# A change to a kernel

A Trainium2 kernel in Tile for eight cores. Each change is traced through the code before it is run; then its result is given, and at the end why.

## The inputs

From the reference program:

~~~python
kernel_name = 'mk_adaln_d1_jaxref_r8_c0a7a7'
~~~

The reference program's inputs, by name, type and shape, before any split over the cores:

~~~text
L0_attn_qkv: bfloat16 [4, 512, 256]
L0_attn_in_proj: bfloat16 [768, 256]
L0_attn_in_proj_bias: bfloat16 [768]
L0_attn_out_w: bfloat16 [256, 256]
L0_attn_out_b: bfloat16 [256]
L0_attn_alibi_slopes: bfloat16 [16]
L0_ffn_gate_w: bfloat16 [8, 256]
L0_ffn_w1: bfloat16 [704, 256]
L0_ffn_w3: bfloat16 [704, 256]
L0_ffn_w2: bfloat16 [256, 704]
L0_ffn_a1: bfloat16 [8, 16, 256]
L0_ffn_b1: bfloat16 [8, 704, 16]
L0_ffn_a3: bfloat16 [8, 16, 256]
L0_ffn_b3: bfloat16 [8, 704, 16]
L0_ffn_a2: bfloat16 [8, 16, 704]
L0_ffn_b2: bfloat16 [8, 256, 16]
L0_c: bfloat16 [4, 256]
L0_wmod: bfloat16 [256, 1536]
~~~

## The kernel

This version passes the check below.

~~~python
import ml_dtypes
import numpy as np
from concourse import bass, mybir
F = mybir.dt.float32
B = mybir.dt.bfloat16
U = mybir.dt.uint32
ALU = mybir.AluOpType
AF = mybir.ActivationFunctionType
NEG = -1.0e30
NWARM = 13
W1, W2, W4, W5, W6 = 2, 2, 2, 15, 8
def input_shard_spec():
    return {
        "L0_attn_qkv": (("core_a", "core_b"), None, None),
        "L0_c": (("core_a", "core_b"), None),
    }
def _bf(a):
    return np.ascontiguousarray(a).astype(ml_dtypes.bfloat16)
def _tables():
    i = np.arange(128)
    kq = np.zeros((2, 36, 768), np.float32)
    aug = np.zeros((36, 2, 16, 32), np.float32)
    order = ((0, 1, 3, 2), (1, 0, 2, 3))
    for h in range(2):
        kq[h, 0, :] = 1.0
        for s in range(4):
            kq[h, 32, s * 128 : s * 128 + 128] = 128 * order[h][s]
            kq[h, 33, s * 128 : s * 128 + 128] = i
            if s % 2 == 0:
                q0 = 512 + s * 64
                kq[h, 32, q0 : q0 + 128] = 128 * order[h][s]
                kq[h, 33, q0 : q0 + 128] = i
        kq[h, 34, 512:640] = 1.0
        kq[h, 35, 512:768] = 1.0
        if h == 0:
            kq[h, 34, 128:256] = NEG
        else:
            kq[h, 35, 384:512] = NEG
    aug[32, 0, :, 18] = -1.0
    aug[33, 0, :, 19] = -1.0
    aug[32, 1, :, 16] = 1.0
    aug[33, 1, :, 17] = 1.0
    aug[34, :, :, 20] = 1.0
    aug[35, :, :, 21] = 1.0
    eidx = np.broadcast_to((np.arange(128) // 16).astype(np.float32)[None, :], (128, 128))
    ones_eo = np.zeros((128, 2, 32), np.float32)
    ones_eo[:, 0, :16] = 1.0
    ones_eo[:, 1, 16:] = 1.0
    sel = np.zeros((128, 2, 128), np.float32)
    hi = np.float32(_bf(np.float32(1e-10)))
    for p in range(2):
        sel[16 * p :: 32, p, :] = hi
        sel[16 * p + 1 :: 32, p, :] = np.float32(1e-10) - hi
    tab = np.concatenate([eidx, ones_eo.reshape(128, 64), sel.reshape(128, 256)], axis=1)
    return _bf(kq), _bf(aug.reshape(36, 1024)), _bf(tab)
def kernel(tc, ins, outs):
    with tc.sbuf_pool(name="sb", bufs=1) as sb, tc.sbuf_pool(name="wk", bufs=2) as wk, tc.psum_pool(
        name="ps", bufs=1
    ) as ps:
        with tc.manual_schedule():
            _body(tc, ins, outs, sb, wk, ps)
def _body(tc, ins, outs, sb, wk, ps):
    nc = tc.nc
    out = outs[0]
    x = ins["L0_attn_qkv"]
    in_proj = ins["L0_attn_in_proj"]
    pbias = ins["L0_attn_in_proj_bias"]
    out_w = ins["L0_attn_out_w"]
    out_b = ins["L0_attn_out_b"]
    slopes = ins["L0_attn_alibi_slopes"]
    gate_w = ins["L0_ffn_gate_w"]
    w1, w3, w2 = ins["L0_ffn_w1"], ins["L0_ffn_w3"], ins["L0_ffn_w2"]
    a1, b1 = ins["L0_ffn_a1"], ins["L0_ffn_b1"]
    a3, b3 = ins["L0_ffn_a3"], ins["L0_ffn_b3"]
    a2, b2 = ins["L0_ffn_a2"], ins["L0_ffn_b2"]
    cin, wmod = ins["L0_c"], ins["L0_wmod"]
    kq_np, aug_np, tab_np = _tables()
    kq_d = nc.inline_tensor(kq_np, name="kq_tab")
    aug_d = nc.inline_tensor(aug_np, name="aug_tab")
    tab_d = nc.inline_tensor(tab_np, name="misc_tab")
    PE, ACT, DVE, POOL = nc.tensor, nc.scalar, nc.vector, nc.gpsimd
    nm = [0]
    def b2t(shape, dt=F):
        nm[0] += 1
        return ps.tile(shape, dt, name=f"pb{nm[0]}", tag="b2", bufs=3)
    def b1t(shape, dt=F):
        nm[0] += 1
        return ps.tile(shape, dt, name=f"pa{nm[0]}", tag="b1", bufs=2)
    def T(shape, name, dt=B):
        return sb.tile(shape, dt, name=name)
    def mm(o, lhsT, rhs, start, stop):
        PE.matmul(o, lhsT=lhsT, rhs=rhs, start=start, stop=stop, skip_group_check=True)
    xt = T([128, 4, 256], "xt")
    kq = T([128, 768], "kq")
    augt = T([128, 2, 16, 32], "augt")
    ipn = T([128, 6, 256], "ipn")
    wvT = T([128, 2, 256], "wvT")
    wp = T([128, 2, 2, 16, 32], "wp")
    vp = T([128, 4, 8, 96], "vp")
    zero = T([128, 512], "zero")
    epsc = T([128, 1], "epsc", F)
    ident = T([128, 128], "ident")
    identf = T([128, 128], "identf", F)
    caus = T([128, 128], "caus")
    DVE.memset(zero[:], 0.0)
    DVE.memset(epsc[:], 1e-5)
    DVE.memset(wp[:], 0.0)
    DVE.memset(vp[:], 0.0)
    hh = nc.sync.partition_id() % 2
    xv = x[0].rearrange("(a i) d -> a i d", i=128)
    for s, tix in enumerate((hh, 1 - hh, 3 - hh, 2 + hh)):
        nc.sync.dma_start(out=xt[:, s], in_=xv[bass.ds(tix, 1)][0])
    ACT.dma_start(out=ipn[:], in_=in_proj.rearrange("(b p) d -> p b d", p=128))
    c_col = T([128, 2], "c_col")
    ACT.dma_start(out=c_col[:], in_=cin[0].rearrange("(k p) -> p k", p=128))
    wm = T([128, 2, 1536], "wm")
    wmv = wmod.rearrange("(k p) n -> p k n", p=128)
    ACT.preload_act_table_set("natural_log_exp_and_others")
    ACT.dma_start(out=wm[:, :, 0:512], in_=wmv[:, :, 0:512])
    POOL.affine_select(
        out=ident[:], in_=zero[:, 0:128], compare_op=ALU.not_equal, fill=1.0, base=0,
        pattern=[[-1, 128]], channel_multiplier=1,
    )
    POOL.memset(augt[:], 0.0)
    POOL.memset(kq[:], 0.0)
    POOL.dma_start(out=augt[0:36].rearrange("p a b c -> p (a b c)"), in_=aug_d[:, :])
    prow = T([1, 768], "prow")
    srow = T([1, 16], "srow")
    orow = T([1, 256], "orow")
    POOL.dma_start(out=prow[:], in_=pbias[None, :])
    POOL.dma_start(out=srow[:], in_=slopes[None, :])
    vb = T([128, 256], "vb")
    POOL.dma_start(out=vb[:], in_=pbias[None, 512:768].to_broadcast([128, 256]))
    nc.sync.dma_start(out=kq[0:36, :], in_=kq_d[bass.ds(hh, 1)][0])
    POOL.affine_select(
        out=caus[:], in_=zero[:, 0:128], compare_op=ALU.is_ge, fill=NEG, base=0,
        pattern=[[1, 128]], channel_multiplier=-1,
    )
    tab = T([128, 448], "tab")
    nc.sync.dma_start(out=tab[:], in_=tab_d[:, :])
    nc.sync.dma_start(out=wm[:, :, 512:1536], in_=wmv[:, :, 512:1536])
    bn_ = {}
    for nme, bt in (("b1", b1), ("b3", b3)):
        bn_[nme] = T([64, 8, 11, 16], nme + "n")
        nc.sync.dma_start(out=bn_[nme][:], in_=bt.rearrange("e (p c) r -> p e c r", c=11))
    b2n = T([64, 8, 4, 16], "b2n")
    nc.sync.dma_start(out=b2n[:], in_=b2.rearrange("e (p c) r -> p e c r", c=4))
    gwn = T([8, 256], "gwn")
    nc.sync.dma_start(out=orow[:], in_=out_b[None, :])
    nc.sync.dma_start(out=gwn[:], in_=gate_w[:, :])
    owT = T([128, 2, 256], "owT")
    w1T = T([128, 2, 704], "w1T")
    w3T = T([128, 2, 704], "w3T")
    a1T = T([128, 2, 128], "a1T")
    a3T = T([128, 2, 128], "a3T")
    w2T = T([128, 6, 256], "w2T")
    a2T = T([128, 6, 128], "a2T")
    FS = [min(f * 128, 576) for f in range(6)]
    for c in range(2):
        nc.sync.dma_start(out=owT[:, c, :], in_=out_w[:, c * 128 : (c + 1) * 128], transpose=True)
    for c in range(2):
        nc.sync.dma_start(out=w1T[:, c, :], in_=w1[:, c * 128 : (c + 1) * 128], transpose=True)
        nc.sync.dma_start(out=w3T[:, c, :], in_=w3[:, c * 128 : (c + 1) * 128], transpose=True)
    for c in range(2):
        for a, aT in ((a1, a1T), (a3, a3T)):
            nc.sync.dma_start(
                out=aT[:, c, :], in_=a.rearrange("e r d -> (e r) d")[:, c * 128 : (c + 1) * 128], transpose=True
            )
    for f, f0 in enumerate(FS):
        nc.sync.dma_start(out=w2T[:, f, :], in_=w2[:, f0 : f0 + 128], transpose=True)
        nc.sync.dma_start(
            out=a2T[:, f, :], in_=a2.rearrange("e r f -> (e r) f")[:, f0 : f0 + 128], transpose=True
        )
    av_ = augt[0:1].rearrange("p s (par a) x -> p s par a x", par=2)
    for s, c0 in ((0, 16), (1, 18)):
        for k in range(2):
            POOL.tensor_scalar(
                av_[:, s, :, :, c0 + k], srow[:].rearrange("p (a par) -> p par a", par=2), 4.0, None, ALU.mult
            )
    for s in range(2):
        POOL.tensor_copy(
            av_[:, s, :, :, 0:16],
            prow[:, s * 256 : s * 256 + 256].rearrange("p (a par d) -> p par a d", par=2, d=16),
        )
    def warm(n, w=512):
        wu = b2t([128, 512])
        for _ in range(n):
            mm(wu[:, 0:w], zero[:, 0:128], zero[:, 0:w], True, True)
    warm(NWARM)
    en = T([128, 2], "en", F)
    rs = T([128, 2], "rs", F)
    sc = T([128, 2], "sc")
    scb = T([128, 2, 128], "scb")
    st = T([128, 4, 6], "st", F)
    mv = T([128, 4, 2], "mv", F)
    lnv = T([128, 4], "lnv", F)
    rstd = T([128, 4], "rstd", F)
    xn = T([128, 4, 256], "xn")
    modc = T([128, 8], "modc", F)
    def mod_cols(dst0, m0):
        p = b1t([128, 4])
        for m in range(2):
            for c in range(2):
                for k in range(2):
                    o = (m0 + m) * 256 + c * 128
                    mm(p[:, m * 2 + c : m * 2 + c + 1], wm[:, k, o : o + 128], sc[:, k : k + 1], k == 0, k == 1)
        DVE.tensor_copy(modc[:, dst0 : dst0 + 2], p[:, 0:2])
        DVE.tensor_scalar(modc[:, dst0 + 2 : dst0 + 4], p[:, 2:4], 1.0, None, ALU.add)
    def stats(k):
        DVE.bn_stats(st[:, k, :], xt[:, k, :])
        DVE.bn_aggr(mv[:, k, :], st[:, k, :])
    def rstds(k0):
        ACT.activation(lnv[:, k0 : k0 + 2], mv[:, k0 : k0 + 2, 1], AF.Ln, bias=epsc[:])
        ACT.activation(rstd[:, k0 : k0 + 2], lnv[:, k0 : k0 + 2], AF.Exp, scale=-0.5)
    def xnorm(k):
        DVE.tensor_scalar(xn[:, k, :], xt[:, k, :], mv[:, k, 0:1], rstd[:, k : k + 1], ALU.subtract, ALU.mult)
    pw = b1t([128, 2, 512], B)
    for c in range(2):
        for b_ in range(4):
            PE.transpose(pw[:, c, b_ * 128 : b_ * 128 + 128], ipn[:, b_, c * 128 : c * 128 + 128], ident[:])
    pv = b1t([128, 2, 256], B)
    for c in range(2):
        for b_ in range(2):
            PE.transpose(pv[:, c, b_ * 128 : b_ * 128 + 128], ipn[:, 4 + b_, c * 128 : c * 128 + 128], ident[:])
    def wpcopy(eng, c, s_):
        eng(
            wp[:, c, s_].rearrange("p (par a) x -> p par a x", par=2)[:, :, :, 0:16],
            pw[:, c, s_ * 256 : s_ * 256 + 256].rearrange("p (a par d) -> p par a d", par=2, d=16),
        )
    ACT.activation(en[:], c_col[:], AF.Exp, scale=-1.0)
    stats(0)
    stats(1)
    rstds(0)
    DVE.tensor_scalar(en[:], en[:], 1.0, None, ALU.add)
    stats(2)
    DVE.reciprocal(rs[:], en[:])
    stats(3)
    rstds(2)
    DVE.tensor_tensor(out=sc[:], in0=rs[:], in1=c_col[:], op=ALU.mult)
    xnorm(0)
    xnorm(1)
    for s_ in (1, 0):
        wpcopy(ACT.copy, 0, s_)
        wpcopy(ACT.copy, 1, s_)
    xnorm(2)
    xnorm(3)
    ACT.copy(wvT[:], pv[:])
    kqT = T([128, 4, 768], "kqT")
    kT, qT = kqT[:, :, 0:512], kqT[:, :, 512:768]
    hT = T([128, 2, 512], "hT")
    hq = hT[:].rearrange("p c (t o i) -> p c t o i", t=2, o=2)
    GO = [0, 1, 2, 3]
    KQ = {}
    def kq_aug(g):
        KQ[g] = b2t([128, 2, 512])
        ws = slice(g * 4, g * 4 + 4)
        mm(KQ[g][:, 0], augt[:, 1, ws, :].rearrange("p a x -> p (a x)"), kq[:, 0:512], True, False)
        mm(KQ[g][:, 1, 0:256], augt[:, 0, ws, :].rearrange("p a x -> p (a x)"), kq[:, 512:768], True, False)
    for g in (0, 2, 1):
        kq_aug(g)
    mod_cols(0, 0)
    pT = [b1t([128, 512], B) for _ in range(2)]
    for k in range(4):
        for c in range(2):
            PE.transpose(pT[c][:, k * 128 : (k + 1) * 128], xn[:, k, c * 128 : (c + 1) * 128], ident[:])
    DVE.tensor_scalar(hT[:, 0, :], pT[0][:], modc[:, 2:3], modc[:, 0:1], ALU.mult, ALU.add)
    ACT.activation(hT[:, 1, :], pT[1][:], AF.Identity, scale=modc[:, 3:4], bias=modc[:, 1:2])
    def kqv(gi, g):
        ws = slice(g * 4, g * 4 + 4)
        p, p2 = KQ[g][:, 0], KQ[g][:, 1, 0:256]
        for c in range(2):
            mm(p, wp[:, c, 1, ws, :].rearrange("p a x -> p (a x)"), hT[:, c, :], False, c == 1)
        for c in range(2):
            mm(p2, wp[:, c, 0, ws, :].rearrange("p a x -> p (a x)"), hq[:, c, :, 0, :], False, c == 1)
        (ACT.copy if gi % 2 == 0 else DVE.tensor_copy)(
            kqT[:, g, :], KQ[g][:].rearrange("p a x -> p (a x)")[:, 0:768]
        )
    def vproj(t):
        p3 = b1t([128, 256])
        for c in range(2):
            mm(p3[:], hT[:, c, t * 128 : (t + 1) * 128], wvT[:, c, :], c == 0, c == 1)
        DVE.tensor_tensor(
            out=vp[:, t].rearrange("p a (two y) -> p a two y", y=48)[:, :, :, 0:16],
            in0=p3[:].rearrange("p (a two y) -> p a two y", two=2, y=16),
            in1=vb[:].rearrange("p (a two y) -> p a two y", two=2, y=16), op=ALU.add,
        )
    kqv(0, 0)
    kqv(1, 2)
    kq_aug(3)
    kqv(2, 1)
    kqv(3, 3)
    attT = T([128, 2, 256], "attT")
    hold = {}
    zsb = T([128, 2, 256], "zsb")
    def score(dst, u, e, par, kb, qs, start):
        G, jj = u
        j = 2 * jj + e
        mm(
            dst, kT[32 * j : 32 * j + 32, par * 2 + G, kb * 128 : (kb + 1) * 128],
            qT[32 * j : 32 * j + 32, par * 2 + G, qs], start, False,
        )
    def score_a(u, par):
        if par == 0:
            EA = wk.tile([128, 2, 2, 2, 256], B, name=f"EA{u[0]}{u[1]}", tag="EA", bufs=3)
            EC = wk.tile([128, 2, 2, 2, 128], B, name=f"EC{u[0]}{u[1]}", tag="EC", bufs=3)
            hold[u] = [EA, EC]
        A = b2t([128, 2, 2, 256])
        for kb in range(2):
            for e in range(2):
                score(A[:, e, kb, :], u, e, par, kb, slice(0, 256), kb == 0)
        for e in range(2):
            mm(A[:, e, 0, 0:128], ident[:], caus[:], False, True)
        ACT.activation(hold[u][0][:, par], A[:], AF.Exp, scale=0.25)
    def score_c(u):
        C = b2t([128, 2, 2, 2, 128])
        for par in range(2):
            for kb in range(2):
                for e in range(2):
                    score(C[:, e, par, kb, :], u, e, par, 2 + kb, slice(128, 256), par == 0 and kb == 0)
        for e in range(2):
            mm(C[:, e, :, 0, :], ident[:], caus[:].unsqueeze(1).to_broadcast([128, 2, 128]), False, True)
        return C
    def exp_c(u, C):
        ACT.activation(hold[u][1][:], C[:], AF.Exp, scale=0.25)
    def zsum(u):
        G, jj = u
        EA, EC = hold[u]
        for par in range(2):
            for kb in range(4):
                for e in range(2):
                    r = slice(64 * jj + 32 * e, 64 * jj + 32 * e + 32)
                    rhs = EA[:, par, e, kb, :] if kb < 2 else EC[:, e, par, kb - 2, :]
                    mm(
                        ZS[r, G, slice(0, 256) if kb < 2 else slice(128, 256)],
                        tab[:, 128 + 32 * par : 160 + 32 * par], rhs, G == 0 and par == 0 and kb == 0, False,
                    )
                    yield
    def zcopy(u):
        G, jj = u
        r = slice(64 * jj, 64 * jj + 64)
        ACT.copy(zsb[r, G, :], ZS[r, G, :])
    def zbc(u):
        G, jj = u
        p = b2t([128, 2, 2, 256])
        for par in range(2):
            for e in range(2):
                r = slice(64 * jj + 32 * e, 64 * jj + 32 * e + 32)
                mm(p[:, e, par, :], tab[r, 192 + 128 * par : 320 + 128 * par], zsb[r, G, :], par == 0, par == 1)
        cc = wk.tile([128, 2, 2, 256], B, name=f"cc{G}{jj}", tag="cc")
        (ACT.copy if u == U4[3] else DVE.tensor_copy)(cc[:], p[:])
        EA, EC = hold[G, jj]
        XA = wk.tile([128, 2, 2, 2, 256], B, name=f"XA{G}{jj}", tag="XA")
        XC = wk.tile([128, 2, 2, 2, 128], B, name=f"XC{G}{jj}", tag="XC")
        for par in range(2):
            DVE.tensor_tensor(
                out=XA[:, par], in0=EA[:, par], in1=cc[:, :, par, :].unsqueeze(2).to_broadcast([128, 2, 2, 256]),
                op=ALU.max,
            )
            DVE.tensor_tensor(
                out=XC[:, :, par], in0=EC[:, :, par],
                in1=cc[:, :, par, 128:256].unsqueeze(2).to_broadcast([128, 2, 2, 128]), op=ALU.max,
            )
        hold[G, jj] += [XA, XC, cc]
    def avs(u):
        G, jj = u
        EA, EC, XA, XC, cc = hold.pop((G, jj))
        for par in range(2):
            blk = slice(32 * par, 32 * par + 32)
            for kb in range(5):
                for e in range(2):
                    j = 2 * jj + e
                    r = slice(32 * j, 32 * j + 32)
                    if kb == 4:
                        mm(AV[r, G, 0:128], v23[:, G * 4 + j, blk], cc[:, e, par, 0:128], False, par == 1)
                        yield
                        continue
                    rx = XA[:, par, e, kb, :] if kb < 2 else XC[:, e, par, kb - 2, :]
                    mm(
                        AV[r, G, slice(0, 256) if kb < 2 else slice(128, 256)], vp[:, kb, G * 4 + j, blk], rx,
                        G == 0 and par == 0 and kb == 0, False,
                    )
                    yield
    def norm(G):
        lz = wk.tile([128, 256], F, name=f"lz{G}", tag="lz")
        rz = wk.tile([128, 256], F, name=f"rz{G}", tag="rz")
        ACT.activation(lz[:], ZS[:, G, :], AF.Ln)
        ACT.activation(rz[:], lz[:], AF.Exp, scale=-1.0)
        DVE.tensor_tensor(out=attT[:, G, :], in0=AV[:, G, :], in1=rz[:], op=ALU.mult)
    def run(*gens):
        gens = list(gens)
        while gens:
            for g_ in list(gens):
                for _ in range(2):
                    if next(g_, 0) == 0:
                        gens.remove(g_)
                        break
    U4 = [(0, 0), (1, 0), (0, 1), (1, 1)]
    score_a(U4[0], 0)
    score_a(U4[0], 1)
    warm(W1)
    vproj(0)
    vproj(1)
    Cn = score_c(U4[0])
    exp_c(U4[0], Cn)
    warm(W2)
    vproj(2)
    vproj(3)
    bT = {}
    bq = {}
    for nme in ("b1", "b3"):
        bq[nme] = T([64, 11, 8, 16], nme + "q")
        POOL.tensor_copy(bq[nme][:], bn_[nme][:].rearrange("p e c r -> p c e r"))
    b2q = T([64, 4, 8, 16], "b2q")
    POOL.tensor_copy(b2q[:], b2n[:].rearrange("p e c r -> p c e r"))
    v23 = T([128, 8, 96], "v23")
    POOL.tensor_tensor(out=v23[:], in0=vp[:, 2], in1=vp[:, 3], op=ALU.add)
    DVE.tensor_copy(scb[:], sc[:].unsqueeze(2).to_broadcast([128, 2, 128]))
    score_a(U4[1], 0)
    DVE.tensor_copy(identf[:], ident[:])
    gg = T([128, 2, 256], "gg", F)
    gs = T([128, 2, 256], "gs", F)
    p = b1t([128, 2, 256])
    for n, m in ((0, 2), (1, 5)):
        for k in range(2):
            mm(p[:, n], scb[:, k, :], wm[:, k, m * 256 : m * 256 + 256], n == 0 and k == 0, n == 1 and k == 1)
    DVE.tensor_copy(gs[:], p[:])
    mod_cols(4, 3)
    sg = T([128, 2, 256], "sg", F)
    raw = T([128, 2, 256], "raw", F)
    POOL.tensor_scalar(sg[:], gs[:], 0.0, 0.5, ALU.is_ge, ALU.subtract)
    POOL.tensor_tensor(out=raw[:], in0=gs[:], in1=sg[:], op=ALU.mult)
    POOL.tensor_scalar(raw[:], raw[:], 0.125, 4.0, ALU.max, ALU.mult)
    POOL.tensor_tensor(out=gg[:], in0=sg[:], in1=raw[:], op=ALU.mult)
    owg = T([128, 2, 256], "owg")
    org = T([1, 256], "org")
    POOL.tensor_tensor(
        out=owg[:], in0=owT[:], in1=gg[:, 0:1, :].to_broadcast([128, 2, 256]), op=ALU.mult
    )
    POOL.tensor_tensor(out=org[:], in0=orow[:], in1=gg[0:1, 0, :], op=ALU.mult)
    POOL.memset(w2T[0:64, 5, :], 0.0)
    POOL.memset(a2T[0:64, 5, :], 0.0)
    ZS = b1t([128, 2, 256])
    AV = b1t([128, 2, 256])
    for n, u in enumerate(U4):
        nxt = U4[n + 1] if n < 3 else None
        if nxt:
            score_a(nxt, 1)
        if n >= 2:
            run(avs(U4[n - 2]), zsum(u))
        else:
            run(zsum(u))
        if nxt:
            Cn = score_c(nxt)
        zcopy(u)
        if nxt:
            exp_c(nxt, Cn)
        zbc(u)
        if n < 2:
            score_a(U4[n + 2], 0)
        if n == 3:
            run(avs(U4[2]))
            norm(0)
    for nme in ("b1", "b3"):
        bT[nme] = T([128, 704], nme + "T")
        p = b2t([128, 11, 64], B)
        for c in range(11):
            PE.transpose(p[:, c, :], bq[nme][:, c].rearrange("p e r -> p (e r)"), ident[0:64, 0:64])
        ACT.copy(bT[nme][:].rearrange("p (i c) -> p i c", c=11), p[:].rearrange("p c i -> p i c"))
    b2r = T([128, 256], "b2r")
    gT = T([128, 2, 8], "gT", F)
    p = b2t([128, 272], B)
    for c in range(4):
        PE.transpose(p[:, c * 64 : c * 64 + 64], b2q[:, c].rearrange("p e r -> p (e r)"), ident[0:64, 0:64])
    for c in range(2):
        PE.transpose(p[:, 256 + 8 * c : 264 + 8 * c], gwn[:, c * 128 : (c + 1) * 128], ident[0:8, 0:8])
    ACT.copy(
        b2r[:].rearrange("p (i c) -> p i c", c=4), p[:, 0:256].rearrange("p (c i) -> p i c", c=4)
    )
    ACT.copy(gT[:], p[:, 256:272].rearrange("p (c e) -> p c e", c=2))
    w2g = T([128, 6, 256], "w2g")
    b2g = T([128, 256], "b2g")
    POOL.tensor_tensor(out=b2g[:], in0=b2r[:], in1=gg[:, 1, :], op=ALU.mult)
    POOL.tensor_tensor(
        out=w2g[:], in0=w2T[:], in1=gg[:, 1:2, :].to_broadcast([128, 6, 256]), op=ALU.mult
    )
    px = b2t([128, 2, 512])[:, :, 0:256]
    for t in range(2):
        mm(px[:, t], ident[:], xt[:, 2 * t, :], True, False)
        mm(px[:, t], kq[0:1, 0:128], org[:], False, False)
    run(avs(U4[3]))
    for t in range(2):
        mm(px[:, t], attT[:, 0, t * 128 : (t + 1) * 128], owg[:, 0, :], False, False)
    norm(1)
    warm(W4, 256)
    x2 = T([128, 2, 256], "x2", F)
    st2 = T([128, 2, 6], "st2", F)
    mv2 = T([128, 2, 2], "mv2", F)
    lnv2 = T([128, 2], "lnv2", F)
    rstd2 = T([128, 2], "rstd2", F)
    xn2 = T([128, 2, 256], "xn2", F)
    for t in range(2):
        mm(px[:, t], attT[:, 1, t * 128 : (t + 1) * 128], owg[:, 1, :], False, True)
    warm(W5, 256)
    for t in range(2):
        DVE.bn_stats(st2[:, t, :], px[:, t])
        DVE.bn_aggr(mv2[:, t, :], st2[:, t, :])
        ACT.activation(lnv2[:, t : t + 1], mv2[:, t, 1:2], AF.Ln, bias=epsc[:])
        ACT.activation(rstd2[:, t : t + 1], lnv2[:, t : t + 1], AF.Exp, scale=-0.5)
    ACT.preload_act_table(AF.Silu)
    h2f = T([128, 2, 256], "h2f", F)
    h2T = T([128, 2, 256], "h2T")
    hp = [b1t([128, 256]) for _ in range(2)]
    for t in range(2):
        DVE.tensor_scalar(xn2[:, t, :], px[:, t], mv2[:, t, 0:1], rstd2[:, t : t + 1], ALU.subtract, ALU.mult)
        for c in range(2):
            PE.transpose(hp[c][:, t * 128 : (t + 1) * 128], xn2[:, t, c * 128 : (c + 1) * 128], identf[:])
    DVE.tensor_scalar(h2f[:, 0, :], hp[0][:], modc[:, 6:7], modc[:, 4:5], ALU.mult, ALU.add)
    ACT.activation(h2f[:, 1, :], hp[1][:], AF.Identity, scale=modc[:, 7:8], bias=modc[:, 5:6])
    DVE.tensor_copy(h2T[:, 0, :], h2f[:, 0, :])
    ACT.copy(h2T[:, 1, :], h2f[:, 1, :])
    warm(W6, 256)
    ACT.copy(x2[:], px)
    P = {}
    def base(f):
        P[f] = b2t([128, 2, 512])
        for n, wt_ in enumerate((w1T, w3T)):
            for c in range(2):
                mm(
                    P[f][:, n, :], wt_[:, c, FS[f] : FS[f] + 128],
                    h2T[:, c, :].unsqueeze(1).to_broadcast([128, 2, 256]), c == 0, False,
                )
    pg = b1t([128, 2, 8])
    for t in range(2):
        for c in range(2):
            mm(pg[:, t, :], h2f[:, c, t * 128 : (t + 1) * 128], gT[:, c, :], c == 0, c == 1)
    zp = b1t([128, 2, 256])
    for n, aT in enumerate((a1T, a3T)):
        for c in range(2):
            mm(zp[:, n, :], aT[:, c, :], h2T[:, c, :], c == 0, c == 1)
    base(0)
    lg = T([128, 2, 8], "lg", F)
    mx = T([128, 2, 8], "mx", F)
    ix = T([128, 2, 8], "ix", U)
    ixf = T([128, 2, 2], "ixf", F)
    oh = T([128, 2, 2, 128], "oh")
    MT = T([128, 2, 256], "MT")
    dd = T([128, 2], "dd", F)
    th = T([128, 2], "th", F)
    rw = T([128, 2, 2], "rw", F)
    for t in range(2):
        DVE.max(mx[:, t, :], pg[:, t, :])
        DVE.max_index(ix[:, t, :], mx[:, t, :], pg[:, t, :])
    DVE.tensor_copy(ixf[:], ix[:, :, 0:2])
    pm = b1t([128, 2, 2, 128], B)
    for s in range(2):
        for t in range(2):
            DVE.tensor_scalar(oh[:, s, t, :], tab[:, 0:128], ixf[:, t, s : s + 1], 2.0, ALU.is_equal, ALU.mult)
            PE.transpose(pm[:, s, t, :], oh[:, s, t, :], ident[:])
    DVE.tensor_copy(MT[:], pm[:].rearrange("p s t i -> p s (t i)"))
    base(1)
    base(2)
    zm = T([128, 2, 2, 256], "zm")
    for n in range(2):
        DVE.tensor_tensor(
            out=zm[:, n], in0=zp[:, n, :].unsqueeze(1).to_broadcast([128, 2, 256]), in1=MT[:], op=ALU.mult
        )
    DVE.tensor_tensor(out=dd[:], in0=mx[:, :, 1], in1=mx[:, :, 0], op=ALU.subtract)
    ACT.activation(th[:], dd[:], AF.Tanh, scale=0.5)
    DVE.tensor_scalar(rw[:, 1, :], th[:], 0.5, 0.5, ALU.mult, ALU.add)
    DVE.tensor_scalar(rw[:, 0, :], th[:], -0.5, 0.5, ALU.mult, ALU.add)
    act = T([128, 6, 512], "act")
    z2p = b1t([128, 512])
    def fin(f):
        p = P.pop(f)
        for n, nme in enumerate(("b1", "b3")):
            mm(p[:, n, :], bT[nme][:, FS[f] : FS[f] + 128], zm[:, n].rearrange("p s t -> p (s t)"), False, True)
        sl = wk.tile([128, 512], B, name=f"sl{f}", tag="sl")
        ACT.activation(sl[:], p[:, 0, :], AF.Silu)
        DVE.tensor_tensor(out=act[:, f, :], in0=p[:, 1, :], in1=sl[:], op=ALU.mult)
    def low(f):
        mm(z2p[:], a2T[:, f, :], act[:, f, :], f == 0, f == 5)
    for step in ("F0", "F1", "B3", "F2", "B4", "L0", "F3", "B5", "L1", "F4", "L2", "F5", "L3", "L4", "L5"):
        {"F": fin, "B": base, "L": low}[step[0]](int(step[1]))
    z2 = T([128, 512], "z2")
    DVE.tensor_tensor(out=z2[:], in0=z2p[:], in1=MT[:].rearrange("p s t -> p (s t)"), op=ALU.mult)
    ob = [T([128, 256], f"ob{t}") for t in range(2)]
    every = [T([128, 8, 256], f"every{t}") for t in range(2)]
    with tc.collective(replica_groups=[list(range(8))], shared_outs=[e_[:] for e_ in every], sems=2) as cc_:
        for t in range(2):
            prev = x2[:, t, :]
            for s_ in range(2):
                y = b1t([128, 256])
                v = slice(s_ * 256 + t * 128, s_ * 256 + t * 128 + 128)
                for f in range(6):
                    mm(y[:], act[:, f, v], w2g[:, f, :], f == 0, False)
                mm(y[:], z2[:, v], b2g[:], False, True)
                dst = wk.tile([128, 256], F, name=f"t1{t}", tag="t1") if s_ == 0 else ob[t]
                DVE.scalar_tensor_tensor(
                    out=dst[:], in0=y[:], scalar=rw[:, s_, t : t + 1], in1=prev, op0=ALU.mult, op1=ALU.add
                )
                prev = dst[:]
            cc_.remote_dma_broadcast_einops(every[t][:], ob[t][:], remote_sem=cc_.sems[t], repeat="R p f -> S p R f")
        for t in range(2):
            cc_.wait_inc(cc_.sems[t], 16, acquire=[every[t][:]])
            for b in range(4):
                (nc.sync if b % 2 == 0 else nc.scalar).dma_start(
                    out=out[b].rearrange("(a i) d -> i a d", i=128)[:, t * 2 : t * 2 + 2, :],
                    in_=every[t][:, 2 * b : 2 * b + 2, :] if t == 0 else every[t][:, 2 * b : 2 * b + 2, :][:, ::-1, :],
                )
~~~

## The check

Each version is built for the chip and then run in the instruction-level simulator with its race detector on. The run must end, and the outputs must be finite and agree with the reference within bounds. A version can fail by a data race, a semaphore race, a deadlock, NaN or inf, wrong values, a read of memory that it has not written, or a refusal by the build. The simulator fills memory that was never written with NaN and refuses most reads of bytes that still belong to an earlier tile. Tile gives a tile its slot at its first write; tiles of one tag take their slots in the order in which the code first writes them, while other ready work may be reordered; a deadlock over slots is found when the kernel is built.

## Change 1, to the kernel above

~~~diff
--- before.py
+++ after.py
@@ -7,6 +7,11 @@
 ALU = mybir.AluOpType
 AF = mybir.ActivationFunctionType
 NEG = -1.0e30
+NEG2 = -1.0e18
+SAFE = 240.0
+AX = mybir.AxisListType
+ET = mybir.EngineType
+I = mybir.dt.int32
 NWARM = 13
 W1, W2, W4, W5, W6 = 2, 2, 2, 15, 8
 def input_shard_spec():
@@ -33,9 +38,9 @@
         kq[h, 34, 512:640] = 1.0
         kq[h, 35, 512:768] = 1.0
         if h == 0:
-            kq[h, 34, 128:256] = NEG
+            kq[h, 34, 128:256] = NEG2
         else:
-            kq[h, 35, 384:512] = NEG
+            kq[h, 35, 384:512] = NEG2
     aug[32, 0, :, 18] = -1.0
     aug[33, 0, :, 19] = -1.0
     aug[32, 1, :, 16] = 1.0
@@ -51,7 +56,10 @@
     for p in range(2):
         sel[16 * p :: 32, p, :] = hi
         sel[16 * p + 1 :: 32, p, :] = np.float32(1e-10) - hi
-    tab = np.concatenate([eidx, ones_eo.reshape(128, 64), sel.reshape(128, 256)], axis=1)
+    hsel = np.zeros((128, 4), np.float32)
+    for j in range(4):
+        hsel[32 * j : 32 * j + 16, j] = 1.0
+    tab = np.concatenate([eidx, ones_eo.reshape(128, 64), sel.reshape(128, 256), hsel], axis=1)
     return _bf(kq), _bf(aug.reshape(36, 1024)), _bf(tab)
 def kernel(tc, ins, outs):
     with tc.sbuf_pool(name="sb", bufs=1) as sb, tc.sbuf_pool(name="wk", bufs=2) as wk, tc.psum_pool(
@@ -136,7 +144,7 @@
         out=caus[:], in_=zero[:, 0:128], compare_op=ALU.is_ge, fill=NEG, base=0,
         pattern=[[1, 128]], channel_multiplier=-1,
     )
-    tab = T([128, 448], "tab")
+    tab = T([128, 452], "tab")
     nc.sync.dma_start(out=tab[:], in_=tab_d[:, :])
     nc.sync.dma_start(out=wm[:, :, 512:1536], in_=wmv[:, :, 512:1536])
     bn_ = {}
@@ -291,6 +299,8 @@
     kqv(3, 3)
     attT = T([128, 2, 256], "attT")
     hold = {}
+    uid = [0]
+    slow = {}
     zsb = T([128, 2, 256], "zsb")
     def score(dst, u, e, par, kb, qs, start):
         G, jj = u
@@ -301,8 +311,9 @@
         )
     def score_a(u, par):
         if par == 0:
-            EA = wk.tile([128, 2, 2, 2, 256], B, name=f"EA{u[0]}{u[1]}", tag="EA", bufs=3)
-            EC = wk.tile([128, 2, 2, 2, 128], B, name=f"EC{u[0]}{u[1]}", tag="EC", bufs=3)
+            uid[0] += 1
+            EA = wk.tile([128, 2, 2, 2, 256], B, name=f"EA{uid[0]}", tag="EA", bufs=3)
+            EC = wk.tile([128, 2, 2, 2, 128], B, name=f"EC{uid[0]}", tag="EC", bufs=3)
             hold[u] = [EA, EC]
         A = b2t([128, 2, 2, 256])
         for kb in range(2):
@@ -310,6 +321,12 @@
                 score(A[:, e, kb, :], u, e, par, kb, slice(0, 256), kb == 0)
         for e in range(2):
             mm(A[:, e, 0, 0:128], ident[:], caus[:], False, True)
+        if slow:
+            for e in range(2):
+                i = (par * 2 + u[0]) * 4 + 2 * u[1] + e
+                for kb in range(2):
+                    for t in range(2):
+                        mm(A[:, e, kb, t * 128 : t * 128 + 128], slow["ones"][:], slow["dg"][:, t, i, :], False, True)
         ACT.activation(hold[u][0][:, par], A[:], AF.Exp, scale=0.25)
     def score_c(u):
         C = b2t([128, 2, 2, 2, 128])
@@ -319,6 +336,12 @@
                     score(C[:, e, par, kb, :], u, e, par, 2 + kb, slice(128, 256), par == 0 and kb == 0)
         for e in range(2):
             mm(C[:, e, :, 0, :], ident[:], caus[:].unsqueeze(1).to_broadcast([128, 2, 128]), False, True)
+        if slow:
+            for e in range(2):
+                for par in range(2):
+                    i = (par * 2 + u[0]) * 4 + 2 * u[1] + e
+                    for kb in range(2):
+                        mm(C[:, e, par, kb, :], slow["ones"][:], slow["dg"][:, 1, i, :], False, True)
         return C
     def exp_c(u, C):
         ACT.activation(hold[u][1][:], C[:], AF.Exp, scale=0.25)
@@ -341,16 +364,17 @@
         ACT.copy(zsb[r, G, :], ZS[r, G, :])
     def zbc(u):
         G, jj = u
+        uid[0] += 1
         p = b2t([128, 2, 2, 256])
         for par in range(2):
             for e in range(2):
                 r = slice(64 * jj + 32 * e, 64 * jj + 32 * e + 32)
                 mm(p[:, e, par, :], tab[r, 192 + 128 * par : 320 + 128 * par], zsb[r, G, :], par == 0, par == 1)
-        cc = wk.tile([128, 2, 2, 256], B, name=f"cc{G}{jj}", tag="cc")
+        cc = wk.tile([128, 2, 2, 256], B, name=f"cc{uid[0]}", tag="cc")
         (ACT.copy if u == U4[3] else DVE.tensor_copy)(cc[:], p[:])
         EA, EC = hold[G, jj]
-        XA = wk.tile([128, 2, 2, 2, 256], B, name=f"XA{G}{jj}", tag="XA")
-        XC = wk.tile([128, 2, 2, 2, 128], B, name=f"XC{G}{jj}", tag="XC")
+        XA = wk.tile([128, 2, 2, 2, 256], B, name=f"XA{uid[0]}", tag="XA")
+        XC = wk.tile([128, 2, 2, 2, 128], B, name=f"XC{uid[0]}", tag="XC")
         for par in range(2):
             DVE.tensor_tensor(
                 out=XA[:, par], in0=EA[:, par], in1=cc[:, :, par, :].unsqueeze(2).to_broadcast([128, 2, 2, 256]),
@@ -381,8 +405,9 @@
                     )
                     yield
     def norm(G):
-        lz = wk.tile([128, 256], F, name=f"lz{G}", tag="lz")
-        rz = wk.tile([128, 256], F, name=f"rz{G}", tag="rz")
+        uid[0] += 1
+        lz = wk.tile([128, 256], F, name=f"lz{uid[0]}", tag="lz")
+        rz = wk.tile([128, 256], F, name=f"rz{uid[0]}", tag="rz")
         ACT.activation(lz[:], ZS[:, G, :], AF.Ln)
         ACT.activation(rz[:], lz[:], AF.Exp, scale=-1.0)
         DVE.tensor_tensor(out=attT[:, G, :], in0=AV[:, G, :], in1=rz[:], op=ALU.mult)
@@ -412,6 +437,9 @@
         POOL.tensor_copy(bq[nme][:], bn_[nme][:].rearrange("p e c r -> p c e r"))
     b2q = T([64, 4, 8, 16], "b2q")
     POOL.tensor_copy(b2q[:], b2n[:].rearrange("p e c r -> p c e r"))
+    sq = T([128, 4, 768], "sq")
+    for g in GO:
+        POOL.tensor_tensor(out=sq[:, g], in0=kqT[:, g], in1=kqT[:, g], op=ALU.mult)
     v23 = T([128, 8, 96], "v23")
     POOL.tensor_tensor(out=v23[:], in0=vp[:, 2], in1=vp[:, 3], op=ALU.add)
     DVE.tensor_copy(scb[:], sc[:].unsqueeze(2).to_broadcast([128, 2, 128]))
@@ -454,10 +482,23 @@
         zcopy(u)
         if nxt:
             exp_c(nxt, Cn)
+        if n == 2:
+            pb = b2t([128, 6, 4, 4])
+            for k in range(6):
+                for g in range(4):
+                    mm(pb[:, k, g, :], sq[:, g, k * 128 : k * 128 + 128], tab[:, 448:452], True, True)
         zbc(u)
+        if n == 2:
+            bm = T([128, 2], "bm", F)
+            DVE.tensor_reduce(out=bm[:, 0:1], in_=pb[:].rearrange("p a b c -> p (a b c)"), axis=AX.X, op=ALU.max)
         if n < 2:
             score_a(U4[n + 2], 0)
         if n == 3:
+            pb1 = b2t([1, 128])
+            PE.transpose(pb1[:], bm[:, 0:1], identf[:])
+            safe = T([1, 1], "safe", I)
+            DVE.tensor_reduce(out=bm[0:1, 1:2], in_=pb1[:], axis=AX.X, op=ALU.max)
+            DVE.tensor_scalar(safe[:], bm[0:1, 1:2], SAFE, None, ALU.is_le)
             run(avs(U4[2]))
             norm(0)
     for nme in ("b1", "b3"):
@@ -487,10 +528,43 @@
     for t in range(2):
         mm(px[:, t], ident[:], xt[:, 2 * t, :], True, False)
         mm(px[:, t], kq[0:1, 0:128], org[:], False, False)
+    ok = nc.values_load(safe[:], engines=(ET.PE, ET.Activation, ET.DVE, ET.Pool), min_val=0, max_val=1)
     run(avs(U4[3]))
+    norm(1)
+    with tc.If(ok == 0):
+        mxs = T([128, 2, 16], "mxs", F)
+        dg = T([128, 2, 16, 128], "dg")
+        ones = T([128, 128], "ones")
+        POOL.memset(ones[:], 1.0)
+        for g in range(4):
+            for j in range(4):
+                Sq = b2t([128, 2, 512])
+                r = slice(32 * j, 32 * j + 32)
+                for t in range(2):
+                    nk = 256 * (t + 1)
+                    mm(Sq[:, t, 0:nk], qT[r, g, t * 128 : t * 128 + 128], kT[r, g, 0:nk], True, False)
+                for t in range(2):
+                    mm(Sq[:, t, t * 256 : t * 256 + 128], caus[:], ident[:], False, True)
+                for t in range(2):
+                    i = g * 4 + j
+                    DVE.tensor_reduce(
+                        out=mxs[:, t, i : i + 1], in_=Sq[:, t, 0 : 256 * (t + 1)], axis=AX.X, op=ALU.max
+                    )
+                    DVE.tensor_scalar(dg[:, t, i, :], ident[:], mxs[:, t, i : i + 1], -1.0, ALU.mult, ALU.mult)
+        slow.update(ones=ones, dg=dg)
+        for u in U4:
+            score_a(u, 0)
+            score_a(u, 1)
+            Cn = score_c(u)
+            exp_c(u, Cn)
+            run(zsum(u))
+            zcopy(u)
+            zbc(u)
+            run(avs(u))
+        norm(0)
+        norm(1)
     for t in range(2):
         mm(px[:, t], attT[:, 0, t * 128 : (t + 1) * 128], owg[:, 0, :], False, False)
-    norm(1)
     warm(W4, 256)
     x2 = T([128, 2, 256], "x2", F)
     st2 = T([128, 2, 6], "st2", F)
~~~

### Trace

1. Hunks, in the diff's order.
- Constants: `NEG2`, `SAFE`, and the aliases `AX`, `ET`, `I`.
- `_tables`: `kq` rows 34 and 35 take `NEG2`. `tab` grows from 448 to 452 columns with `hsel`.
- `tab` tile: 452 columns.
- `uid` and `slow`: names of EA, EC, cc, XA, XC, lz, rz. Tags and bufs stay.
- `score_a` and `score_c`: extra matmuls if `slow` is filled.
- `sq` [128,4,768] bf16, written by POOL.
- Loop n==2: `pb` (tag b2), 24 matmuls, a reduce into `bm`. Loop n==3: `pb1` (b2), `safe`.
- `values_load`; `norm(1)` moves ahead of the attT[0] matmuls; a `tc.If` block with `mxs`, `dg`, `ones`, `Sq` (b2) and a second attention pass.

2. Constants. Does -1e18 still mask? Exp of 0.25 * -1e18 is 0, the same as for -1e30. The smaller size matters for `sq`: the masked key row (row 20 or 21 of a head) holds about -1e18, whose square, 1e36, is finite in bf16. The old -1e30 would have squared to infinity, and infinity times the zero in `hsel` would be NaN. `hsel[32 * j : 32 * j + 16, j] = 1.0` leaves rows 16 to 31 at zero. Rows 22 to 31 of `kqT` are defined, because `wp` and `augt` are zero filled over their 32 columns. No NaN arises here.

3. `tab`. 128 + 64 + 256 + 4 = 452, the tile's width. Old slices (0:128, 128:192, 192:448) do not move, and `tab[:, 448:452]` is loaded by the same DMA.

4. `sq`. POOL reads `kqT` (SBUF) and writes SBUF, so GpSimd's ban on PSUM is respected. All four `kqv` calls come earlier in the code and write all 768 columns: `KQ[g]` viewed flat, 0:768, is 512 + 256 columns, both filled. `sb` is a bufs=1 pool with one tile per name, so nothing overwrites kqT before the If.

5. `pb`. Shape [128,6,4,4] fp32 is 384 bytes, one bank. Trips: k=0,g=0 writes columns 0:4 from `sq[:,0,0:128]`; k=3,g=1 writes 52:56; k=5,g=3 writes 92:96 from columns 640:768. Each has start True. Does the repeated clear hurt? The Trainium skill's PSUM page says that such a start clears the bank's bits, not its data, and every piece here is a single matmul with nothing to accumulate, so the 96 columns survive. DVE reduces all 96 into `bm[:,0:1]`, with one PSUM input.

6. Slots of b2 (3 slots of two banks; with b1's two, eight banks). At n=2 the order of first writes is A(U3,1), C(U3), pb, zbc's p. A and C are freed by the exps on ACT, issued before zbc. pb's reduce stands on DVE behind zbc's cc copy and maxima. Does zbc's p need pb's slot? With C and pb in two slots, p takes A's, which its exp frees. At n=3 p takes C's; pb1 can take pb's after the reduce. The XA maxima of n=2 need the slot from n=0, read by `avs(U4[0])`, issued earlier in that trip. No cycle.

7. `pb1` and `safe`. The transpose takes fp32 [128,1] with fp32 `identf` into fp32 [1,128]; `identf` was written before the loop. The reduce writes `bm[0:1, 1:2]`, the next instruction reads that cell, and the semaphores are Tile's. `safe` int32 receives 0 or 1, inside the bounds of `values_load`. Only four engines load it; the block contains work on precisely PE, ACT, DVE and POOL, with no SP instruction. How the builder treats the absent SP is not shown in the printed lines.

8. Moved `norm(1)`. It reads ZS[:,1] and AV[:,1] after `run(avs(U4[3]))`, and writes attT[:,1]. The attT[:,0] matmuls read norm(0)'s output. If the branch is not taken, every tile read later was written outside it: attT by both norms. `mxs`, `dg`, `ones` are read only inside.

9. The slow block, b2 slots. `px` holds one slot, leaving two. Sq trip g=0,j=0 takes one, j=1 the other, j=2 waits for DVE's reduces of j=0, which depend on nothing later. `score_a` twice, then `score_c`: C waits for the first A's exp. zbc's p waits for the second A's exp. These all come earlier on ACT. EA has three slots; each u's EA is finished by its own `zbc`. Closed.

10. Sq values. `Sq[:, t, 0:nk]` fits bank t; nk is 256 or 512. `qT[r...]` and `kT[r...]` share partitions 32j. Causal: `caus` as lhsT against `ident` gives caus[key, query] transposed to query on partitions; added at 0:128 for t=0 and 256:384 for t=1. `score_a` masks kb 0 on queries 0:128 and `score_c` masks kb 2 on queries 128:256, so these agree. Two row tiles in one bank? Both t matmuls of a head use one row tile and separate banks, with the 128-row mask matmul behind them. The Trainium skill's warning about TensorE writes concerns different row tiles of one tiling mode; a new head goes to another tile.

11. Shift. `dg` is ident times -max, so ones.T @ dg gives -max[q] on every partition. Index i = g*4+j with g = par*2+G and j = 2*jj+e equals `(par * 2 + u[0]) * 4 + 2 * u[1] + e`. In A, t selects the query half; in C, queries 128:256 use t=1. Bf16 rounding of the max is the same for every key of a query and cancels in AV/ZS. `ident` rows times a finite max give no NaN: the diagonal key is never masked.

12. Second accumulation into ZS and AV. For (0,0), start is set at G=0, par=0, kb=0, clearing quadrants 0 and 1 of the bank; (1,0) then finds clear bits and overwrites with its full 256-column kb=0 write. (0,1) does the same for quadrants 2 and 3. Old sums vanish. `zsb` is rewritten by zcopy before zbc reads it. `hold[u]` is refilled by score_a, since avs popped it. Names differ through `uid`.

13. px around the block. Its starts precede it, in its own banks, so no Sq or A start clears its bits. b1 still holds ZS and AV; hp comes later, after their last readers. New space is about 6 KiB for sq, 8 KiB for dg and little else; growth is small.

14. Forecast. No fault was found on the path taken or on the other. The riskiest new access is the read of `safe` into four engines' registers and the branch built on it; the write `DVE.tensor_scalar(safe[:], bm[0:1, 1:2], SAFE, None, ALU.is_le)` closes its data side. What remains open is the builder's handling of an If under `manual_schedule`, on four engines. A pass is expected.

Verdict before the run: it passes the check (chance of passing: 74 in 100).

### Result

The version deadlocked.

~~~text
concourse.bass_interp.DeadlockException: Deadlock detected!
Tile pb43_817 (needed by I-812, BassTileConditionalBlock from kernel.py::534) is waiting for a slot of tag 'b2' of pool 'ps' (bufs=3); only 1 of that tag's slots is held (by pb42_769), but this control-flow block can't start until as many are free as its body uses.
If the tiles on a line above must be live at the same time, raise bufs= for their tag or give some of them another tag.
Core 0, ins I-1387, InstMatmult from kernel.py::100 deadlocked waiting for instruction I-1381, InstTensorTensor from kernel.py::413 to complete in instruction I-1387
Core 0, ins I-1387, InstMatmult from kernel.py::100 deadlocked waiting for instruction I-812, BassTileConditionalBlock from kernel.py::534 to start in instruction I-1387
Core 0, ins I-1388, InstMatmult from kernel.py::100 deadlocked waiting for instruction I-1381, InstTensorTensor from kernel.py::413 to complete in instruction I-1388
Core 0, ins I-1388, InstMatmult from kernel.py::100 deadlocked waiting for instruction I-1387, InstMatmult from kernel.py::100 to start in instruction I-1388
Core 0, ins I-1390, InstMatmult from kernel.py::100 deadlocked waiting for instruction I-1388, InstMatmult from kernel.py::100 to start in instruction I-1390
Core 0, ins I-1398, InstMatmult from kernel.py::100 deadlocked waiting for instruction I-138
~~~

## Trying a fix

The message says that `pb43`, needed by the conditional block I-812, waits because `pb42` holds one of the three `b2` slots. Recounting `nm` makes `pb42` the `px` tile, written before `tc.If`, and `pb43` the first `Sq`. The added body writes sixteen `Sq` tiles, then A, A, C and zbc's `p` per unit, so it uses all three slots. The block starts only with all three free, while `px` stays live until after the join. The two slots that step 9 rotates through are therefore insufficient. The later matmuls I-1387 and I-1388 wait in turn on the block; the message is cut after them. This repair frees the third slot at entry. Writing `px` after the block does so without changing tags, bank counts or the body. The other tags from which the body takes new tiles have no tile live across its entry.

~~~diff
--- before.py
+++ after.py
@@ -525,8 +525,4 @@
         out=w2g[:], in0=w2T[:], in1=gg[:, 1:2, :].to_broadcast([128, 6, 256]), op=ALU.mult
     )
-    px = b2t([128, 2, 512])[:, :, 0:256]
-    for t in range(2):
-        mm(px[:, t], ident[:], xt[:, 2 * t, :], True, False)
-        mm(px[:, t], kq[0:1, 0:128], org[:], False, False)
     ok = nc.values_load(safe[:], engines=(ET.PE, ET.Activation, ET.DVE, ET.Pool), min_val=0, max_val=1)
     run(avs(U4[3]))
@@ -564,4 +560,8 @@
         norm(0)
         norm(1)
+    px = b2t([128, 2, 512])[:, :, 0:256]
+    for t in range(2):
+        mm(px[:, t], ident[:], xt[:, 2 * t, :], True, False)
+        mm(px[:, t], kq[0:1, 0:128], org[:], False, False)
     for t in range(2):
         mm(px[:, t], attT[:, 0, t * 128 : (t + 1) * 128], owg[:, 0, :], False, False)
~~~

At the block's entry every earlier `b2` tile has its last reader behind it, so all three slots can be free. After the join `px` takes a slot, starts both of its banks and accumulates in the same order as before. No space is added. The remaining risk is a fault hidden by the deadlock: the branch on four engines, the register load of `safe`, or values in the second pass. That leaves a pass likely. Chance of passing: 82 in 100.

The patched version passed the check.

The run confirms that the block starts once `px` is first written after it; which arm was taken is not shown, and the patched version was not run on a chip. The patch cures the fault for the check and keeps all of the change. It gives up issuing `px`'s four `ident` and `org` matmuls before `avs(U4[3])`. Raising `bufs` offers no other place: `b2` and `b1` already fill PSUM's eight banks.

## Why change 1 failed

Tile schedules an `If` as one unit, and the message adds the rule on slots that decides the case: waiting inside the body for an earlier body tile does not make up for a slot missing at the start. Before the change no `tc.If` stood in the kernel. Each `b2` tile then took its slot on its own at its first write, so the tiles written while `px` was live could rotate through the other two slots.

On a chip. The build stops while the instructions are being ordered, so no program exists and nothing reaches a chip.

The trace in hindsight. Step 9 went wrong. It counted correctly, "`px` holds one slot, leaving two", then ran the body as if its tiles took slots one by one: "j=2 waits for DVE's reduces of j=0". That assumes the block may start with two slots free and make do by release and reuse inside the `If`. The printed code showed what to add up: `bufs=3`, `px` written before `with tc.If(ok == 0):` and accumulated into by the attT matmuls after it, and a body with 32 fresh `b2t` calls.

Step 13 noticed `px` living across the block but asked about its accumulation bits, not its slot. Step 14 named the `If` under `manual_schedule` as open, yet tied it to engines rather than slots; the patched version passed with the same four engines. Step 6 drew its no-cycle conclusion from straight-line code, where rotation does work; that result does not carry into the block.

To carry over. When allocations from a shared tag move into a Tile `If`, add the slots its body uses to those of tiles live across the block and compare with `bufs`; here reuse inside the body did not bring the demand at entry down to the two slots that could be free.
